# A change to a kernel

A Trainium2 kernel in Tile. Each change is traced through the code before it is run; then its result is given, and at the end why.

## The inputs

From the reference program:

~~~python
kernel_name = 'mk_adaln_d2_jaxref_r8_933ce2'
~~~

The reference program's inputs, by name, type and shape:

~~~text
L0_attn_hidden_states: float32 [1, 1024, 256]
L0_attn_q_a_w: float32 [192, 256]
L0_attn_q_a_ln_w: float32 [192]
L0_attn_q_b_w: float32 [3072, 192]
L0_attn_kv_a_w: float32 [1088, 256]
L0_attn_kv_a_ln_w: float32 [64]
L0_attn_kv_b_w: float32 [4096, 64]
L0_attn_o_w: float32 [256, 2048]
L0_attn_sp_q_w: float32 [256, 256]
L0_attn_sp_k_w: float32 [256, 256]
L0_attn_sp_v_w: float32 [256, 256]
L0_attn_sp_o_w: float32 [256, 256]
L0_attn_gate_w: float32 [2, 256]
L0_attn_gate_b: float32 [2]
L0_ffn_Wg: float32 [8, 256, 256]
L0_ffn_Wu: float32 [8, 256, 256]
L0_ffn_Wd: float32 [8, 256, 256]
L0_ffn_Wr: float32 [256, 8]
L0_ffn_temperature: float32 [1]
L0_c: float32 [1, 256]
L0_wmod: float32 [256, 1536]
L1_attn_Wq: float32 [256, 256]
L1_attn_bq: float32 [256]
L1_attn_Wk: float32 [256, 256]
L1_attn_bk: float32 [256]
L1_attn_Wv: float32 [256, 256]
L1_attn_bv: float32 [256]
L1_attn_Wo: float32 [256, 256]
L1_attn_bo: float32 [256]
L1_ffn_shared_w1: float32 [2, 256, 176]
L1_ffn_shared_b1: float32 [2, 176]
L1_ffn_shared_w2: float32 [2, 176, 256]
L1_ffn_shared_b2: float32 [2, 256]
L1_ffn_routed_w1: float32 [16, 256, 176]
L1_ffn_routed_b1: float32 [16, 176]
L1_ffn_routed_w2: float32 [16, 176, 256]
L1_ffn_routed_b2: float32 [16, 256]
L1_ffn_centroids: float32 [16, 256]
L1_ffn_bias: float32 [16]
L1_c: float32 [1, 256]
L1_wmod: float32 [256, 1536]
~~~

## The kernel

This version passes the check below.

~~~python
from contextlib import ExitStack
import concourse.bass as bass
import concourse.tile as tile
from concourse import mybir
from concourse.masks import make_causal_mask, make_identity
from concourse._compat import with_exitstack
F32 = mybir.dt.float32
BF16 = mybir.dt.bfloat16
AF = mybir.ActivationFunctionType
ALU = mybir.AluOpType
AX = mybir.AxisListType
P = 128
T = 1024
NT = T // P
HID = 256
NH = 16
DN, DR, DV = 128, 64, 128
QR, KVR = 192, 64
PW = 32
NG = NH * PW // P
LN_EPS, RMS_EPS = 1e-5, 1e-6
NE0 = 8
NE1, TOPK1 = 16, 4
FF1 = 176
ZONE_LO, ZONE_HI, ZONE_C = 0.5 - 0.2876820724517809, 0.5, 0.36787944117144233
MASKED = -1e30
@with_exitstack
def adaln_two_layers(ctx: ExitStack, tc: tile.TileContext, a: dict, out: bass.AP):
    nc = tc.nc
    pool = lambda name, bufs=1, **kw: tc.tile_pool(name=name, bufs=bufs, **kw)
    base = ctx.enter_context(pool("base"))
    small = ctx.enter_context(pool("small", 4))
    tmp = ctx.enter_context(pool("tmp", 2))
    psum = ctx.enter_context(pool("psum", 2, space=bass.MemoryType.PSUM))
    sc_tile = lambda: psum.tile([P, T], F32, tag="sc", name="sc")
    mm_tile = lambda: psum.tile([P, 512], F32, tag="mm", name="mm", bufs=4)
    turn = [0]
    def evacuate(dst, src):
        turn[0] ^= 1
        if turn[0]:
            nc.scalar.copy(dst, src)
        else:
            nc.vector.tensor_copy(dst, src)
    x = base.tile([P, NT, HID], F32, name="x")
    xv = a["x"].rearrange("o (t p) d -> p (o t) d", p=P)
    for i in range(2):
        nc.sync.dma_start(x[:, 4 * i : 4 * i + 4, :], xv[:, 4 * i : 4 * i + 4, :])
    cT = base.tile([P, 4], F32, name="cT")
    nc.sync.dma_start(cT[:, 0:2], a["c0"].rearrange("o (k p) -> p (o k)", p=P))
    nc.sync.dma_start(cT[:, 2:4], a["c1"].rearrange("o (k p) -> p (o k)", p=P))
    ident = base.tile([P, P], F32, name="ident")
    make_identity(nc, ident)
    ident16 = base.tile([P, P], BF16, name="ident16")
    nc.vector.tensor_copy(ident16, ident)
    cmask = base.tile([P, P], F32, name="cmask")
    make_causal_mask(nc, cmask, MASKED)
    mask_q = base.tile([P, P], BF16, name="mask_q")
    nc.vector.tensor_copy(mask_q, cmask)
    nc.gpsimd.memset(cmask, 0.0)
    nc.gpsimd.affine_select(
        out=cmask, in_=cmask, compare_op=ALU.is_ge, fill=MASKED, base=0,
        pattern=[[1, P]], channel_multiplier=-1,
    )
    mask_k = base.tile([P, P], BF16, name="mask_k")
    nc.vector.tensor_copy(mask_k, cmask)
    ranks_first = {}
    for n in (NE0, NE1):
        low = base.tile([P, n, n], F32, tag=f"low{n}", name=f"low{n}")
        nc.gpsimd.memset(low, 1.0)
        nc.gpsimd.affine_select(
            out=low, in_=low, compare_op=ALU.is_ge, fill=0.0, base=-1,
            pattern=[[1, n], [-1, n]], channel_multiplier=0,
        )
        ranks_first[n] = low
    cs = base.tile([P, 4], F32, name="cs")
    nc.scalar.activation(cs, cT, AF.Silu)
    one = base.tile([1, 1], F32, name="one")
    nc.vector.memset(one, 1.0)
    modT, gates_bc, by_token = {}, {}, {}
    def modulation(l, between=None):
        with pool(f"wmod{l}") as wmp:
            wm = wmp.tile([P, 2, 6 * HID], F32, name="wm")
            for i in range(3):
                cols = slice(i * 512, (i + 1) * 512)
                nc.sync.dma_start(wm[:, :, cols], a[f"wmod{l}"].rearrange("(k p) m -> p k m", p=P)[:, :, cols])
            if between is not None:
                between()
            crep = wmp.tile([P, 2, P], F32, name="crep")
            nc.vector.tensor_copy(crep, cs[:, 2 * l : 2 * l + 2].unsqueeze(2).to_broadcast([P, 2, P]))
            mrep = wmp.tile([P, 6 * HID], F32, name="mrep")
            yield
            for i in range(3):
                cols = slice(i * 512, (i + 1) * 512)
                ps = mm_tile()
                for k in range(2):
                    nc.tensor.matmul(ps, crep[:, k, :], wm[:, k, cols], start=(k == 0), stop=(k == 1))
                evacuate(mrep[:, cols], ps)
                yield
            pm = mm_tile()
            for i in (0, 1, 2, 3, 6, 7, 8, 9):
                nc.tensor.matmul(
                    pm[:, i : i + 1], mrep[0:1, i * P : (i + 1) * P], one, start=True, stop=True
                )
            mt = base.tile([P, 12], F32, tag=f"modT{l}", name=f"modT{l}")
            for i in (0, 6):
                nc.vector.tensor_copy(mt[:, i : i + 2], pm[:, i : i + 2])
                nc.vector.tensor_scalar_add(mt[:, i + 2 : i + 4], pm[:, i + 2 : i + 4], 1.0)
            modT[l] = mt
            if l == 1:
                by_token["shift"] = base.tile([P, HID], F32, name="shift_bc")
                nc.vector.tensor_copy(by_token["shift"], mrep[:, 3 * HID : 4 * HID])
                by_token["scale"] = base.tile([P, HID], F32, name="scale_bc")
                nc.vector.tensor_scalar_add(by_token["scale"], mrep[:, 4 * HID : 5 * HID], 1.0)
            g = mrep.rearrange("p (h c m) -> p h c m", h=2, c=3)[:, :, 2, :]
            gb = base.tile([P, 512], F32, tag=f"gbc{l}", name=f"gbc{l}")
            by = gb.rearrange("p (h m) -> p h m", h=2)
            nc.vector.tensor_scalar(by, g, 0.0, 2.0, ALU.is_ge, ALU.mult)
            nc.vector.tensor_scalar_add(gb, gb, -1.0)
            nc.vector.scalar_tensor_tensor(g, g, -1.0, g, ALU.mult, ALU.max)
            nc.vector.scalar_tensor_tensor(by, g, 0.25, by, ALU.max, ALU.mult)
            gates_bc[l] = gb
    hT = base.tile([P, 2, T], F32, name="hT")
    def layernorm(l, which, keep=None):
        mt = modT[l]
        s0 = 6 * which
        for i in range(2):
            st = small.tile([P, 4, 6], F32, name="st")
            mv = small.tile([P, 4, 2], F32, name="mv")
            for t in range(4):
                nc.vector.bn_stats(st[:, t, :], x[:, 4 * i + t, :])
                nc.vector.bn_aggr(mv[:, t, :], st[:, t, :])
            rs = small.tile([P, 4], F32, name="rs")
            nc.vector.tensor_scalar_add(rs, mv[:, :, 1], LN_EPS)
            sd = small.tile([P, 4], F32, name="sd")
            nc.scalar.activation(sd, rs, AF.Sqrt)
            rstd = small.tile([P, 4], F32, name="rstd")
            nc.vector.reciprocal(rstd, sd)
            pts = [mm_tile() for _ in range(2)]
            for t in range(4):
                tt = 4 * i + t
                n = tmp.tile([P, HID], F32, name="n") if keep is None else keep[:, tt, :]
                nc.vector.tensor_scalar(
                    n, x[:, tt, :], mv[:, t, 0:1], rstd[:, t : t + 1], ALU.subtract, ALU.mult
                )
                if keep is not None:
                    nc.vector.tensor_mul(n, n, by_token["scale"])
                    nc.vector.tensor_add(n, n, by_token["shift"])
                for k in range(2):
                    nc.tensor.transpose(pts[k][:, t * P : (t + 1) * P], n[:, k * P : (k + 1) * P], ident)
            for k in range(2):
                dst = hT[:, k, i * 512 : (i + 1) * 512]
                if keep is None:
                    nc.scalar.activation(
                        dst, pts[k], AF.Identity,
                        bias=mt[:, s0 + k : s0 + k + 1], scale=mt[:, s0 + 2 + k : s0 + 3 + k],
                    )
                else:
                    evacuate(dst, pts[k])
    def small_weights(wp, ws):
        wt = []
        for name, m in zip(ws, (512, 512, HID)):
            w = wp.tile([P, 2, m], F32, tag=name, name=name)
            nc.sync.dma_start(w, a[name].rearrange("(k p) m -> p k m", p=P))
            wt.append(w)
        return wt
    def small_projections(wt, qkv, put_q, put_k):
        qT = qkv.tile([P, NG, T], F32, name="qT")
        kT = qkv.tile([P, NG, T], F32, name="kT")
        v = qkv.tile([P, NT, NH, PW], F32, name="v")
        nc.gpsimd.memset(v[:, :, :, 16:], 0.0)
        nc.gpsimd.memset(v[:, :, :, 16:17], 1.0)
        ready = set()
        def parts():
            for g in range(NG):
                for dst, w, put in ((kT, wt[1], put_k), (qT, wt[0], put_q)):
                    for i in range(2):
                        ps = mm_tile()
                        for k in range(2):
                            nc.tensor.matmul(
                                ps, w[:, k, g * P : (g + 1) * P], hT[:, k, i * 512 : (i + 1) * 512],
                                start=(k == 0), stop=(k == 1),
                            )
                        put(dst, g, i, ps)
                        if (dst is qT) and i == 1:
                            ready.add(g)
                        yield
            for t in range(NT):
                ps = mm_tile()
                for k in range(2):
                    nc.tensor.matmul(
                        ps[:, :HID], hT[:, k, t * P : (t + 1) * P], wt[2][:, k, :], start=(k == 0), stop=(k == 1)
                    )
                evacuate(v[:, t, :, :16], ps[:, :HID].rearrange("p (h d) -> p h d", d=16))
                yield
        return (qT, kT, v), ready, parts()
    def small_attention(sp, qT, kT, v, causal, ready, fill):
        rows = [slice(PW * j, PW * (j + 1)) for j in range(4)]
        nmp = []
        for i in range(2):
            z = sp.tile([P, 4, 4, PW], F32, tag=f"nmp{i}", name="nmp", bufs=1)
            nc.gpsimd.memset(z, 0.0)
            nmp.append(z)
        units = [(half, g) for half in range(2) for g in range(NG)]
        state = {}
        def first_items(u):
            half, g = units[u]
            items = []
            for qi in range(4):
                qt = 4 * half + qi
                nk = (qt + 1) * P if causal else T
                for c0 in range(0, nk, 512):
                    items.append((qi, c0 // 512, min(nk, c0 + 512) - c0, causal and c0 + 512 >= nk))
            return items
        def first_pair(u, item, pair):
            half, g = units[u]
            qi, c, n, diag = item
            qt = 4 * half + qi
            if "mx" not in state.setdefault(u, {}):
                state[u]["mx"] = sp.tile([P, 4, 2, 4], F32, name="mx", bufs=6)
                if causal and half == 0:
                    nc.gpsimd.memset(state[u]["mx"][:, :, 1, :], MASKED)
            mx = state[u]["mx"]
            sc = sc_tile().rearrange("p (j k) -> p j k", j=2)
            for i in range(2):
                r = rows[2 * pair + i]
                nc.tensor.matmul(
                    sc[:, i, :n], qT[r, g, qt * P : (qt + 1) * P], kT[r, g, c * 512 : c * 512 + n],
                    start=True, stop=not diag,
                )
            yield
            for i in range(2 * diag):
                nc.tensor.matmul(sc[:, i, n - P : n], ident16, mask_q, start=False, stop=True)
            yield
            nc.vector.tensor_reduce(mx[:, qi, c, 2 * pair : 2 * pair + 2], sc[:, :, :n], AX.X, ALU.max)
        def put_maximum(u):
            half, g = units[u]
            z = nmp[u % 2]
            nc.vector.tensor_reduce(
                z[:, :, :, 17], state[u]["mx"].rearrange("p q c j -> p q j c"), AX.X, ALU.max, negate=True
            )
            ps = mm_tile()
            for qi in range(4):
                nc.tensor.transpose(
                    ps[:, qi * P : (qi + 1) * P], z[:, qi, :, :].rearrange("p j d -> p (j d)"), ident
                )
            q2 = sp.tile([P, 512], F32, name="q2", bufs=2)
            nc.vector.tensor_add(q2, qT[:, g, half * 512 : (half + 1) * 512], ps)
            state[u]["q2"] = q2
        def second_pair(u, kc, pair, pt, q0, wide):
            half, g = units[u]
            diag = causal and kc >= 4 * half
            if wide:
                sc = sc_tile().rearrange("p (j k) -> p j k", j=2)
                tiles = [sc[:, i, :] for i in range(2)]
            else:
                tiles = [mm_tile() for _ in range(2)]
            for i, ps in enumerate(tiles):
                r = rows[2 * pair + i]
                nc.tensor.matmul(
                    ps[:, q0:], kT[r, g, kc * P : (kc + 1) * P], state[u]["q2"][r, q0:],
                    start=True, stop=not diag,
                )
            yield
            for ps in tiles if diag else []:
                nc.tensor.matmul(ps[:, q0 : q0 + P], ident16, mask_k, start=False, stop=True)
            yield
            if wide:
                nc.scalar.activation(pt[:, 2 * pair : 2 * pair + 2, q0:], sc[:, :, q0:], AF.Exp)
                return
            for i, ps in enumerate(tiles):
                nc.scalar.activation(pt[:, 2 * pair + i, q0:], ps[:, q0:], AF.Exp)
        def together(*pairs):
            for _ in range(3):
                for it in pairs:
                    next(it, None)
        def over_v(four, p2):
            u, kc0 = steps[four[0]][:2]
            half, g = units[u]
            av = mm_tile()
            for n in four:
                _, kc, _, q0, _ = steps[n]
                pt = pts.pop(n)
                for j in range(4):
                    nc.tensor.matmul(
                        av[PW * j : PW * (j + 1), q0:], v[:, kc, 4 * g + j, :], pt[:, j, q0:],
                        start=(n == four[0]), stop=(n == four[-1]),
                    )
            if kc0 == 0:
                state[u]["cu"] = p2.tile([P, 512], F32, name="cu", bufs=2)
                nc.scalar.copy(state[u]["cu"], av)
            else:
                nc.vector.tensor_add(state[u]["cu"], state[u]["cu"], av)
            return u if steps[four[-1]][2] else None
        def divided(u, p2, nrm):
            half, g = units[u]
            ps = mm_tile()
            for qi in range(4):
                nc.tensor.transpose(ps[:, qi * P : (qi + 1) * P], state[u]["cu"][:, qi * P : (qi + 1) * P], ident)
            by = ps.rearrange("p (q j d) -> p q j d", q=4, d=PW)
            rs = p2.tile([P, 4, 4], F32, name="rs", bufs=2)
            nc.vector.reciprocal(rs, by[:, :, :, 16])
            nc.vector.tensor_mul(
                nrm[:, 4 * half : 4 * half + 4, 4 * g : 4 * g + 4, :],
                by[:, :, :, :16], rs.unsqueeze(3).to_broadcast([P, 4, 4, 16]),
            )
            del state[u]
        steps = []
        for u, (half, g) in enumerate(units):
            nkc = 4 * half + 4 if causal else NT
            for kc in range(nkc):
                steps.append((u, kc, kc == nkc - 1, max(0, kc - 4 * half) * P if causal else 0, nkc))
        pts = {}
        firsts = [(u, item) for u in range(len(units)) for item in first_items(u)]
        ahead = NT + 3
        for u, item in firsts[:ahead]:
            while units[u][1] not in ready:
                next(fill)
            together(first_pair(u, item, 0), first_pair(u, item, 1))
            for _ in range(4):
                next(fill, None)
            if u == 0 and item == first_items(0)[-1]:
                put_maximum(0)
        for _ in fill:
            pass
        p2, nrm = yield
        done = None
        for i in range(len(steps) + 2):
            if i < len(steps):
                u, kc, last, q0, nkc = steps[i]
                pts[i] = p2.tile([P, 4, 512], F32, name="pt", bufs=7)
                now = firsts[i + ahead : i + ahead + 1]
                second = lambda pair: second_pair(u, kc, pair, pts[i], q0, not now)
                if now:
                    for pair in range(2):
                        together(first_pair(*now[0], pair), second(1 - pair))
                else:
                    together(second(0), second(1))
            if i % 4 == 1:
                if i > 4:
                    ended = over_v(range(i - 5, i - 1), p2)
                    if done is not None:
                        divided(done, p2, nrm)
                    done = ended
                if i < len(steps) and kc == nkc - 3 and u + 1 < len(units):
                    put_maximum(u + 1)
        divided(done, p2, nrm)
        yield
    def small_output(sp, nrm, wo, put, bv=None, bo=None):
        cT = sp.tile([P, 4, 512], F32, tag="pt", name="pt", bufs=7).rearrange("p (k i) m -> p k (i m)", k=2)
        for i in range(2):
            for k in range(2):
                ps = mm_tile()
                for q in range(4):
                    nc.tensor.transpose(
                        ps[:, q * P : (q + 1) * P],
                        nrm[:, 4 * i + q, 8 * k : 8 * k + 8, :].rearrange("p h d -> p (h d)"), ident,
                    )
                dst = cT[:, k, i * 512 : (i + 1) * 512]
                if bv is None:
                    evacuate(dst, ps)
                else:
                    nc.scalar.activation(dst, ps, AF.Identity, bias=bv[:, k : k + 1])
        for t in range(NT):
            ps = mm_tile()
            for k in range(2):
                nc.tensor.matmul(
                    ps[:, :HID], cT[:, k, t * P : (t + 1) * P], wo[:, k, :],
                    start=(k == 0), stop=(k == 1 and bo is None),
                )
            if bo is not None:
                nc.tensor.matmul(ps[:, :HID], bo[0], bo[1], start=False, stop=True)
            put(t, ps[:, :HID])
    acc = base.tile([P, NT, HID], F32, name="acc")
    with pool("l0a") as l0, pool("mla") as ml:
        lnw = l0.tile([P, 2], F32, name="lnw")
        gate_b = l0.tile([P, 2], F32, name="gate_b")
        q0T = l0.tile([P, T], F32, name="q0T")
        mixT = l0.tile([P, T], F32, name="mixT")
        gsm = l0.tile([P, NT, 2], F32, name="gsm")
        cos = ml.tile([P, T], F32, name="cos")
        sin = ml.tile([P, T], F32, name="sin")
        scale = (DN + DR) ** -0.5
        wq0 = ml.tile([P, NH, KVR], F32, name="wq0")
        wq1 = ml.tile([P, NH, KVR], F32, name="wq1")
        nc.gpsimd.memset(wq1[64:128], 0.0)
        wvo = ml.tile([P, NH // 2, HID], F32, name="wvo")
        kv32 = ml.tile([P, 4 * NT, KVR], F32, name="kv32")
        def low_rank(lr, wA):
            lg = lr.tile([P, NT, 2], F32, name="lg")
            qa = lr.tile([P, NT, QR + KVR], F32, name="qa")
            sq = lr.tile([P, NT, 2], F32, name="sq")
            junk = lr.tile([P, QR], F32, name="junk")
            for t in range(NT):
                ps = mm_tile()
                for k in range(2):
                    nc.tensor.matmul(
                        ps[:, : QR + KVR + 2], hT[:, k, t * P : (t + 1) * P], wA[:, k, :],
                        start=(k == 0), stop=(k == 1),
                    )
                nc.vector.tensor_copy(qa[:, t, :], ps[:, : QR + KVR])
                nc.vector.tensor_add(lg[:, t, :], ps[:, QR + KVR : QR + KVR + 2], gate_b)
                nc.scalar.activation(junk, qa[:, t, :QR], AF.Square, accum_out=sq[:, t, 0:1])
                nc.scalar.activation(junk[:, :KVR], qa[:, t, QR:], AF.Square, accum_out=sq[:, t, 1:2])
            nc.vector.tensor_scalar(sq[:, :, 0], sq[:, :, 0], 1.0 / QR, RMS_EPS, ALU.mult, ALU.add)
            nc.vector.tensor_scalar(sq[:, :, 1], sq[:, :, 1], 1.0 / KVR, RMS_EPS, ALU.mult, ALU.add)
            sd = lr.tile([P, NT, 2], F32, name="sdq")
            nc.scalar.activation(sd, sq, AF.Sqrt)
            rn = lr.tile([P, NT, 2], F32, name="rn")
            nc.vector.reciprocal(rn, sd)
            yield
            for i in range(2):
                pts = [mm_tile() for _ in range(2)]
                for j in range(4):
                    t = 4 * i + j
                    nc.vector.tensor_scalar_mul(qa[:, t, :QR], qa[:, t, :QR], rn[:, t, 0:1])
                    nc.vector.tensor_scalar_mul(qa[:, t, QR:], qa[:, t, QR:], rn[:, t, 1:2])
                    for k in range(2):
                        nc.tensor.transpose(
                            pts[k][:, j * P : (j + 1) * P], qa[:, t, k * P : (k + 1) * P], ident
                        )
                for k, dst in enumerate((q0T, mixT)):
                    nc.scalar.activation(
                        dst[:, i * 512 : (i + 1) * 512], pts[k], AF.Copy, scale=lnw[:, k : k + 1]
                    )
                yield
            gm = lr.tile([P, NT], F32, name="gm")
            nc.vector.tensor_reduce(gm, lg, AX.X, ALU.max)
            nc.vector.tensor_sub(lg, lg, gm.unsqueeze(2).to_broadcast([P, NT, 2]))
            nc.scalar.activation(gsm, lg, AF.Exp)
            gs = lr.tile([P, NT], F32, name="gs")
            nc.vector.tensor_reduce(gs, gsm, AX.X, ALU.add)
            nc.vector.reciprocal(gs, gs)
            nc.vector.tensor_mul(gsm, gsm, gs.unsqueeze(2).to_broadcast([P, NT, 2]))
        def latents_by_token(ab):
            kvt = ab.tile([P, NT, KVR], F32, name="kvt")
            ps = mm_tile()
            for t in range(NT):
                nc.tensor.transpose(
                    ps[:, t * KVR : (t + 1) * KVR], mixT[64:128, t * P : (t + 1) * P], ident[64:128, 64:128]
                )
            evacuate(kvt, ps.rearrange("p (t m) -> p t m", t=NT))
            by = kv32.rearrange("p (t b) m -> p t b m", b=4)
            for r in range(4):
                for b in range(4):
                    nc.sync.dma_start(by[32 * r : 32 * r + 32, :, b, :], kvt[32 * b : 32 * b + 32])
            yield
        def fold_weights(qn, wkv, wo):
            for m, n in ((slice(0, P), P), (slice(P, QR), 64)):
                for b in range(2):
                    ps = mm_tile()[0:n, :]
                    for i in range(8):
                        h = 8 * b + (i ^ 1)
                        nc.tensor.matmul(
                            ps[:, 64 * i : 64 * i + 64], qn[:, h, m], wkv[:, 0, h, :], start=True, stop=True
                        )
                        if i == 3:
                            yield
                    by = ps.rearrange("p (h m) -> p h m", h=8)
                    if n == P:
                        nc.scalar.mul(wq0[:, 8 * b : 8 * b + 8, :], by, scale)
                    else:
                        nc.scalar.mul(wq1[0:64, 8 * b : 8 * b + 8, :], by, scale)
                    yield
            for b in range(4):
                ps = mm_tile()
                for i in range(2):
                    for j in range(2):
                        h = 4 * b + 2 * i + j
                        nc.tensor.matmul(
                            ps[64 * j : 64 * j + 64, i * HID : (i + 1) * HID],
                            wkv[:, 1, h, :], wo[:, h, :], start=True, stop=True,
                        )
                nc.scalar.copy(wvo[:, 2 * b : 2 * b + 2, :], ps.rearrange("p (i m) -> p i m", i=2))
                yield
        with pool("pat") as pat:
            sp_o = pat.tile([P, 2, HID], F32, name="sp_o")
            kone = pat.tile([P, 1], F32, name="kone")
            def put_q(dst, g, i, ps):
                nc.scalar.mul(dst[:, g, i * 512 : (i + 1) * 512], ps, 0.25)
            def put_k(dst, g, i, ps):
                nc.scalar.activation(dst[:, g, i * 512 : (i + 1) * 512], ps, AF.Identity, bias=kone)
            with pool("absorb") as ab:
                qn = ab.tile([P, NH, QR], F32, name="qn")
                wkv = ab.tile([P, 2, NH, KVR], F32, name="wkv")
                wo = ab.tile([P, NH, HID], F32, name="wo")
                wA = ab.tile([P, 2, QR + KVR + 2], F32, name="wA")
                wt = []
                def loads():
                    nc.sync.dma_start(wA, a["wA"].rearrange("(k p) m -> p k m", p=P))
                    nc.sync.dma_start(lnw, a["lnw"].rearrange("(k p) -> p k", p=P))
                    nc.sync.dma_start(gate_b, a["gate_b"].partition_broadcast(P))
                    nc.sync.dma_start(kone, a["k_one"].rearrange("(p o) -> p o", o=1))
                    wt.extend(small_weights(ab, ("sp_q", "sp_k", "sp_v")))
                    nc.sync.dma_start(qn, a["q_nope"].rearrange("h p m -> p h m"))
                    for i in range(2):
                        nc.sync.dma_start(
                            wkv[:, i], a["kv_b"][:, i * P : (i + 1) * P, :].rearrange("h p m -> p h m")
                        )
                    nc.sync.dma_start(wo, a["o"].rearrange("(h p) m -> p h m", p=P))
                    nc.sync.dma_start(sp_o, a["sp_o"].rearrange("(k p) m -> p k m", p=P))
                    nc.sync.dma_start(cos, a["cos"])
                    nc.sync.dma_start(sin, a["sin"])
                for _ in modulation(0, loads):
                    pass
                layernorm(0, 0)
                with tc.manual_schedule(engines={mybir.EngineType.PE}):
                    qkv, ready, parts = small_projections(wt, pat, put_q, put_k)
                    with pool("lowrank") as lr:
                        low = low_rank(lr, wA)
                        next(low)
                        while 0 not in ready:
                            next(parts)
                        for _ in low:
                            pass
                    def fill():
                        yield from parts
                        yield from latents_by_token(ab)
                        yield from fold_weights(qn, wkv, wo)
                        yield from modulation(1)
                    att = small_attention(pat, *qkv, False, ready, fill())
                    next(att)
            with pool("pat2") as pat2:
                nrm = pat2.tile([P, NT, NH, 16], F32, name="nrm")
                with tc.manual_schedule(engines={mybir.EngineType.PE}):
                    att.send((pat2, nrm))
                small_output(
                    pat2, nrm, sp_o,
                    lambda t, ps: nc.vector.tensor_scalar_mul(acc[:, t, :], ps, gsm[:, t, 1:2]),
                )
        with pool("mla1") as m1, pool("mla2", 2) as m2:
            kf = [[m1.tile([P, T], F32, tag=f"kf{i}{j}", name="kf") for j in range(2)] for i in range(2)]
            for i in range(2):
                nc.gpsimd.tensor_copy(kf[i][0][64:128, :], mixT[64:128, :])
                nc.scalar.copy(kf[i][1][0:64, :], mixT[64:128, :])
            wts, qfs, prs, sums, pts, cxs, bcs, rws, avs = {}, {}, {}, {}, {}, {}, {}, {}, {}
            def turned(dst, at, ps, i, mul):
                cols = slice(i * 512, (i + 1) * 512)
                sw = m2.tile([P, 512], F32, name="sw")
                for s in range(4):
                    src, to = slice(32 * s, 32 * s + 32), slice(32 * (s ^ 1), 32 * (s ^ 1) + 32)
                    nc.scalar.mul(sw[to, :], ps[src, :], mul)
                t1 = m2.tile([P, 512], F32, name="t1")
                nc.vector.scalar_tensor_tensor(t1, ps, mul, cos[:, cols], ALU.mult, ALU.mult)
                nc.gpsimd.tensor_mul(sw, sw, sin[:, cols])
                for j in range(2):
                    pe = slice(64 * j, 64 * j + 64)
                    nc.gpsimd.tensor_add(dst[j][pe, at], t1[pe, :], sw[pe, :])
            def weights_of(p):
                wk = m2.tile([P, 2, P], F32, name="wk")
                nc.sync.dma_start(wk, a["k_pe"][:, p * P : (p + 1) * P].rearrange("(k p) m -> p k m", p=P))
                wpe = m2.tile([P, 2, P], F32, name="wpe")
                nc.sync.dma_start(wpe, a["q_pe"][:, p * P : (p + 1) * P].rearrange("(k p) m -> p k m", p=P))
                wts[p] = (wk, wpe)
            def key_part(p, i):
                cols = slice(i * 512, (i + 1) * 512)
                ps = mm_tile()
                for k in range(2):
                    nc.tensor.matmul(ps, wts[p][0][:, k, :], hT[:, k, cols], start=(k == 0), stop=(k == 1))
                turned(kf[p % 2], cols, ps, i, 1.0)
            def query_part(p, i, turn):
                cols = slice(i * 512, (i + 1) * 512)
                ps = mm_tile()
                if turn:
                    qfs[p, i] = [m2.tile([P, 512], F32, tag=f"qf{j}", name="qf", bufs=3) for j in range(2)]
                    w0, w1 = wts[p][1][:, 0, :], wts[p][1][:, 1, :]
                else:
                    w0 = wq0[:, 2 * p : 2 * p + 2, :].rearrange("p h m -> p (h m)")
                    w1 = wq1[:, 2 * p : 2 * p + 2, :].rearrange("p h m -> p (h m)")
                nc.tensor.matmul(ps, w0, q0T[:, cols], start=True, stop=False)
                nc.tensor.matmul(ps, w1, mixT[:, cols], start=False, stop=True)
                if turn:
                    turned(qfs[p, i], slice(0, 512), ps, i, scale)
                else:
                    nc.scalar.copy(qfs[p, i][1][0:64, :], ps[0:64, :])
                    nc.scalar.copy(qfs[p, i][0][64:128, :], ps[64:128, :])
            units = [(p, i) for p in range(NH // 2) for i in range(2)]
            def scores(n):
                u, t, j = n // 8, n % 8 // 2, n % 2
                p, i = units[u]
                if n % 8 == 0:
                    sums[u] = m2.tile([P, 4, 2], F32, name="ssum", bufs=3)
                sc = sc_tile()
                for k in range(2):
                    c = slice(k * 512, (k + 1) * 512)
                    nc.tensor.matmul(
                        sc[:, c], qfs[p, i][j][:, t * P : (t + 1) * P], kf[p % 2][j][:, c], start=True, stop=True
                    )
                nmax = small.tile([P, 1], F32, name="nmax")
                nc.vector.tensor_reduce(nmax, sc, AX.X, ALU.max, negate=True)
                pr = m2.tile([P, T], F32, name="pr", bufs=3)
                nc.scalar.activation(pr, sc, AF.Exp, bias=nmax, accum_out=sums[u][:, t, j : j + 1])
                prs[n] = pr
            def transposed(n):
                u, t, j = n // 8, n % 8 // 2, n % 2
                if n % 8 == 0:
                    pts[u] = [m2.tile([P, T // 32, P], F32, tag=f"pt{k}", name="pt") for k in range(2)]
                nc.vector.transpose(
                    pts[u][j][:, :, 32 * t : 32 * t + 32], prs.pop(n).rearrange("p (b k) -> p b k", k=32)
                )
            def one_over_sums(u):
                rsum = m2.tile([P, 4, 2], F32, name="rsum")
                nc.vector.reciprocal(rsum, sums.pop(u))
                rws[u] = m1.tile([P, 4, 2, 64], F32, name="rw")
                nc.gpsimd.tensor_copy(rws[u], rsum.unsqueeze(3).to_broadcast([P, 4, 2, 64]))
            def by_latent(u):
                rw = rws.pop(u)
                ps = mm_tile()
                for t in range(4):
                    nc.tensor.transpose(
                        ps[:, t * P : (t + 1) * P], rw[:, t, :, :].rearrange("p j m -> p (j m)"), ident
                    )
                bcs[u] = m1.tile([P, 4, P], F32, name="bc")
                nc.scalar.copy(bcs[u], ps.rearrange("p (t q) -> p t q", t=4))
            def over_latents(u, part):
                n = T // 32 // 4
                if part == 0:
                    avs[u] = [mm_tile() for _ in range(4)]
                pt, av = pts[u], avs[u]
                for b in range(n * part, n * part + n):
                    for r in range(4):
                        row = slice(32 * r, 32 * r + 32)
                        for j in range(2):
                            nc.tensor.matmul(
                                av[r][64 * j : 64 * j + 64, :P], kv32[row, b, :], pt[j][row, b, :],
                                start=(b == 0), stop=(b == 4 * n - 1),
                            )
                if part < 3:
                    return
                del pts[u], avs[u]
                cxs[u] = m2.tile([P, 4, P], F32, name="cx")
                bc = bcs.pop(u)
                for r in range(4):
                    q = slice(32 * r, 32 * r + 32)
                    nc.vector.tensor_mul(
                        cxs[u][:, :, q], av[r][:, :P].rearrange("p (t q) -> p t q", t=4), bc[:, :, q]
                    )
            def out_part(u, t):
                p, i = units[u]
                ps = mm_tile()
                nc.tensor.matmul(ps[:, :HID], cxs[u][:, t, :], wvo[:, p, :], start=True, stop=True)
                nc.vector.scalar_tensor_tensor(
                    acc[:, 4 * i + t, :], ps[:, :HID], gsm[:, 4 * i + t, 0:1], acc[:, 4 * i + t, :],
                    ALU.mult, ALU.add,
                )
            beside = {}
            def at(n, fn, *args):
                beside.setdefault(n, []).append((fn, args))
            for u, (p, i) in enumerate(units):
                n = 8 * u
                at(n + 8, by_latent, u)
                for part in range(4):
                    at(n + 9 + part, over_latents, u, part)
                for t, m in enumerate((14, 15, 16, 16)):
                    at(n + m, out_part, u, t)
                if i == 0:
                    if p + 1 < NH // 2:
                        at(n, weights_of, p + 1)
                if p + 1 < NH // 2:
                    at(n + 5, query_part, p + 1, i, True)
                    at(n + 6, query_part, p + 1, i, False)
                    at(n + (7 if i == 0 else 0), key_part, p + 1, i)
            with tc.manual_schedule(engines={mybir.EngineType.PE}):
                weights_of(0)
                key_part(0, 0)
                query_part(0, 0, True)
                key_part(0, 1)
                query_part(0, 0, False)
                scores(0)
                scores(1)
                query_part(0, 1, True)
                query_part(0, 1, False)
                for n in range(8 * len(units)):
                    if n % 8 == 0 and n:
                        one_over_sums(n // 8 - 1)
                    if n + 2 < 8 * len(units):
                        scores(n + 2)
                    transposed(n)
                    for fn, args in beside.pop(n, []):
                        fn(*args)
                one_over_sums(len(units) - 1)
                for n in sorted(beside):
                    for fn, args in beside[n]:
                        fn(*args)
    def residual(gate):
        for t in range(NT):
            nc.vector.tensor_mul(acc[:, t, :], acc[:, t, :], gate)
            nc.vector.tensor_add(x[:, t, :], x[:, t, :], acc[:, t, :])
    residual(gates_bc[0][:, :HID])
    def by_expert(ap, n):
        return ap.unsqueeze(2).to_broadcast([P, NT, n])
    def top_mask(rt, s, n, k):
        sj = s.unsqueeze(2).to_broadcast([P, NT, n, n])
        se = s.unsqueeze(3).to_broadcast([P, NT, n, n])
        gt = rt.tile([P, NT, n, n], F32, name="gt")
        eq = rt.tile([P, NT, n, n], F32, name="eq")
        nc.vector.tensor_tensor(gt, sj, se, ALU.is_gt)
        nc.vector.tensor_tensor(eq, sj, se, ALU.is_equal)
        nc.vector.tensor_mul(eq, eq, ranks_first[n].unsqueeze(1).to_broadcast([P, NT, n, n]))
        nc.vector.tensor_add(gt, gt, eq)
        mask = rt.tile([P, NT, n], F32, name="mask")
        nc.vector.tensor_reduce(mask, gt, AX.X, ALU.add)
        nc.vector.tensor_scalar(mask, mask, float(k) - 0.5, None, ALU.is_lt)
        return mask
    def normalize(rt, w, n):
        s = rt.tile([P, NT], F32, name="wsum_n")
        nc.vector.tensor_reduce(s, w, AX.X, ALU.add)
        nc.vector.tensor_scalar_max(s, s, 1e-8)
        nc.vector.reciprocal(s, s)
        nc.vector.tensor_mul(w, w, by_expert(s, n))
    def router_sigmoid(rt, w, n, neg):
        ps = mm_tile()
        for t in range(NT):
            for k in range(2):
                nc.tensor.matmul(
                    ps[:, t * n : (t + 1) * n], hT[:, k, t * P : (t + 1) * P], w[:, k, :],
                    start=(k == 0), stop=(k == 1),
                )
        sg = rt.tile([P, NT, n], F32, name="sigm")
        flat = sg.rearrange("p t e -> p (t e)")
        nc.vector.tensor_scalar(flat, ps[:, : NT * n], neg, 87.0, ALU.mult, ALU.min)
        nc.scalar.activation(flat, flat, AF.Exp)
        nc.vector.tensor_scalar_add(flat, flat, 1.0)
        nc.vector.reciprocal(flat, flat)
        return sg
    layernorm(0, 1)
    with pool("l0f") as rt, pool("l0f2", 2) as f2, pool("ew", 3) as ew:
        wr = rt.tile([P, 2, NE0], F32, name="wr")
        nc.sync.dma_start(wr, a["wr"].rearrange("(k p) e -> p k e", p=P))
        tmpr = rt.tile([P, 1], F32, name="tmpr")
        nc.sync.dma_start(tmpr, a["temperature"].partition_broadcast(P))
        nc.vector.reciprocal(tmpr, tmpr)
        shape = [P, NT, NE0]
        nc.vector.tensor_scalar_mul(tmpr, tmpr, -1.0)
        inh = router_sigmoid(rt, wr, NE0, tmpr)
        zone = rt.tile(shape, F32, name="zone")
        nc.vector.tensor_scalar(zone, inh, ZONE_LO, None, ALU.is_ge)
        nc.vector.scalar_tensor_tensor(zone, inh, ZONE_HI, zone, ALU.is_le, ALU.mult)
        dist = rt.tile(shape, F32, name="dist")
        nc.vector.tensor_scalar_add(dist, inh, -ZONE_C)
        nc.vector.scalar_tensor_tensor(dist, dist, -1.0, dist, ALU.mult, ALU.max)
        wts = rt.tile(shape, F32, name="wts")
        nc.scalar.activation(wts, dist, AF.Exp, scale=-1.0 / 0.1)
        fb = rt.tile(shape, F32, name="fb")
        nc.scalar.activation(fb, dist, AF.Exp, scale=-1.0 / 0.3)
        nc.vector.tensor_mul(wts, wts, zone)
        none = rt.tile([P, NT], F32, name="none")
        nc.vector.tensor_reduce(none, wts, AX.X, ALU.add)
        nc.vector.tensor_scalar(none, none, 1e-8, None, ALU.is_lt)
        some = rt.tile([P, NT], F32, name="some")
        nc.vector.tensor_scalar(some, none, -1.0, 1.0, ALU.mult, ALU.add)
        mask = top_mask(rt, fb, NE0, 2)
        nc.vector.tensor_mul(fb, fb, mask)
        normalize(rt, fb, NE0)
        nc.vector.tensor_mul(wts, wts, by_expert(some, NE0))
        nc.vector.tensor_mul(fb, fb, by_expert(none, NE0))
        nc.vector.tensor_add(wts, wts, fb)
        normalize(rt, wts, NE0)
        for e in range(NE0):
            w = ew.tile([P, 3, 2, HID], F32, tag="ew", name="w")
            for i, name in enumerate(("wg", "wu", "wd")):
                nc.sync.dma_start(w[:, i], a[name][e].rearrange("(k p) f -> p k f", p=P))
            he = f2.tile([P, 2, T], F32, name="he")
            for f in range(2):
                for i in range(2):
                    cols = slice(i * 512, (i + 1) * 512)
                    gu = sc_tile()
                    for s in range(2):
                        for k in range(2):
                            nc.tensor.matmul(
                                gu[:, s * 512 : (s + 1) * 512], w[:, s, k, f * P : (f + 1) * P], hT[:, k, cols],
                                start=(k == 0), stop=(k == 1),
                            )
                    sg = f2.tile([P, 512], F32, name="sg", bufs=3)
                    nc.scalar.activation(sg, gu[:, :512], AF.Silu)
                    nc.vector.tensor_mul(he[:, f, cols], gu[:, 512:], sg)
            for t in range(NT):
                ps = mm_tile()
                for f in range(2):
                    nc.tensor.matmul(
                        ps[:, :HID], he[:, f, t * P : (t + 1) * P], w[:, 2, f, :],
                        start=(f == 0), stop=(f == 1),
                    )
                if e == 0:
                    nc.vector.tensor_scalar_mul(acc[:, t, :], ps[:, :HID], wts[:, t, 0:1])
                else:
                    nc.vector.scalar_tensor_tensor(
                        acc[:, t, :], ps[:, :HID], wts[:, t, e : e + 1], acc[:, t, :], ALU.mult, ALU.add
                    )
    residual(gates_bc[0][:, HID:])
    layernorm(1, 0)
    with pool("l1a") as l1:
        bias = l1.tile([P, 2, NG], F32, name="bias")
        nc.sync.dma_start(bias, a["l1_bias"].rearrange("b (g p) -> p b g", p=P))
        bv = l1.tile([P, 2], F32, name="bv")
        nc.sync.dma_start(bv, a["l1_bv"].rearrange("(k p) -> p k", p=P))
        bo = l1.tile([1, HID], F32, name="bo")
        nc.sync.dma_start(bo, a["l1_bo"].rearrange("(o m) -> o m", o=1))
        ones = l1.tile([1, P], F32, name="ones")
        nc.vector.memset(ones, 1.0)
        alibi = a["alibi"].rearrange("(g j) t -> j g t", j=4)
        def put_q(dst, g, i, ps):
            nc.vector.tensor_scalar(
                dst[:, g, i * 512 : (i + 1) * 512], ps, bias[:, 0, g : g + 1], 0.25, ALU.add, ALU.mult
            )
        def put_k(dst, g, i, ps):
            nc.scalar.activation(
                dst[:, g, i * 512 : (i + 1) * 512], ps, AF.Identity, bias=bias[:, 1, g : g + 1]
            )
            if i == 1:
                for j in range(4):
                    nc.sync.dma_start(dst[PW * j + 16 : PW * j + 17, g, :], alibi[j : j + 1, g, :])
        wt = small_weights(l1, ("l1_q", "l1_k", "l1_v"))
        wo = l1.tile([P, 2, HID], F32, name="wo")
        nc.sync.dma_start(wo, a["l1_o"].rearrange("(k p) m -> p k m", p=P))
        nrm = l1.tile([P, NT, NH, 16], F32, name="nrm")
        with tc.manual_schedule(engines={mybir.EngineType.PE}):
            qkv, ready, parts = small_projections(wt, l1, put_q, put_k)
            att = small_attention(l1, *qkv, True, ready, parts)
            next(att)
            att.send((l1, nrm))
        def put(t, ps):
            at = tmp.tile([P, HID], F32, name="at")
            nc.vector.tensor_mul(at, ps, gates_bc[1][:, :HID])
            nc.vector.tensor_add(x[:, t, :], x[:, t, :], at)
        small_output(l1, nrm, wo, put, bv, (ones, bo))
    layernorm(1, 1, keep=acc)
    with pool("l1f") as rt, pool("l1f2", 2) as f2, pool("ew1", 3) as ew, pool(
        "dram", space=bass.MemoryType.DRAM
    ) as dram:
        wr = rt.tile([P, 2, NE1], F32, name="wr")
        nc.sync.dma_start(wr, a["centroids"].rearrange("(k p) e -> p k e", p=P))
        rb = rt.tile([P, NE1], F32, name="rb")
        nc.sync.dma_start(rb, a["route_bias"].partition_broadcast(P))
        b1 = rt.tile([P, 9, 3], F32, name="b1")
        nc.sync.dma_start(b1, a["moe_b1"].rearrange("n c p -> p n c"))
        shape = [P, NT, NE1]
        gat = router_sigmoid(rt, wr, NE1, -1.0)
        nc.vector.tensor_add(gat, gat, rb.unsqueeze(1).to_broadcast(shape))
        mask = top_mask(rt, gat, NE1, TOPK1)
        nc.vector.tensor_mul(gat, gat, mask)
        normalize(rt, gat, NE1)
        gT = rt.tile([NE1, T], F32, name="gT")
        for i in range(2):
            ps = mm_tile()
            for t in range(4):
                nc.tensor.transpose(ps[:NE1, t * P : (t + 1) * P], gat[:, 4 * i + t, :], ident)
            evacuate(gT[:, i * 512 : (i + 1) * 512], ps[:NE1, :])
        gD = dram.tile([NE1, T], F32, name="gD")
        nc.sync.dma_start(gD, gT)
        def gates_of(n):
            g = f2.tile([P, 3, T], F32, name="gate")
            for s in range(2):
                row = gD[2 * n + s, :]
                nc.sync.dma_start(g[:, s, :], row.partition_broadcast(P))
                nc.sync.dma_start(g[64 * s : 64 * s + 64, 2, :], row.partition_broadcast(64))
            return g
        sums = [mm_tile() for _ in range(4)]
        for n in range(9):
            w = ew.tile([P, 3 * 2 * HID], F32, tag="ew", name="w")
            w1 = w[:, :768].rearrange("p (k m) -> p k m", k=2)
            w2 = w[:, 768:].rearrange("p (c m) -> p c m", c=3)
            nc.sync.dma_start(w1, a["moe_w1"][n].rearrange("(k p) m -> p k m", p=P))
            nc.sync.dma_start(w2, a["moe_w2"][n].rearrange("(c p) m -> p c m", p=P))
            g = gates_of(n - 1) if n else None
            he = f2.tile([P, 3, T], F32, name="he1")
            for c in range(3):
                ps = sc_tile()
                for k in range(2):
                    for i in range(2):
                        nc.tensor.matmul(
                            ps[:, i * 512 : (i + 1) * 512], w1[:, k, c * P : (c + 1) * P],
                            hT[:, k, i * 512 : (i + 1) * 512], start=(k == 0), stop=(k == 1),
                        )
                nc.scalar.activation(he[:, c, :], ps, AF.Relu, bias=b1[:, n, c : c + 1])
                if n:
                    nc.vector.tensor_mul(he[:, c, :], he[:, c, :], g[:, c, :])
            for c in range(3):
                for t in range(NT):
                    nc.tensor.matmul(
                        sums[t // 2][:, t % 2 * HID : (t % 2 + 1) * HID],
                        he[:, c, t * P : (t + 1) * P], w2[:, c, :],
                        start=(n == 0 and c == 0 and t % 2 == 0), stop=(n == 8 and c == 2 and t % 2 == 1),
                    )
        ov = out.rearrange("o (t p) d -> p (o t) d", p=P)
        for t in range(NT):
            nc.vector.tensor_add(acc[:, t, :], acc[:, t, :], sums[t // 2][:, t % 2 * HID : (t % 2 + 1) * HID])
            nc.vector.tensor_mul(acc[:, t, :], acc[:, t, :], gates_bc[1][:, HID:])
            nc.vector.tensor_add(x[:, t, :], x[:, t, :], acc[:, t, :])
            if t % 2:
                nc.sync.dma_start(ov[:, t - 1 : t + 1, :], x[:, t - 1 : t + 1, :])
def _tables(np):
    f = np.float32
    inv = (f(1.0) / f(10000.0) ** (np.arange(0, DR, 2, dtype=f) / f(DR))).astype(f)
    ang = np.outer(np.arange(T, dtype=f), inv).astype(f)
    cos, sin = np.cos(ang).astype(f).T, np.sin(ang).astype(f).T
    start = 2.0 ** -(2.0 ** -(np.log2(NH) - 3))
    slopes = np.array([start * start**i for i in range(NH)], f)
    alibi = slopes[:, None] * (np.arange(T, dtype=f) - f(T - 1))[None, :]
    return np.tile(cos, (4, 1)), np.concatenate([-sin, sin, -sin, sin]), alibi.astype(f)
def _laid_out(np, d):
    c = np.ascontiguousarray
    def heads(w):
        w = w.reshape(w.shape[0], NH, 16)
        return c(np.concatenate([w, np.zeros_like(w)], 2).reshape(w.shape[0], NH * PW))
    def head_vector(b, behind=0.0, last=0.0):
        o = np.zeros((NH, PW), np.float32)
        o[:, :16] = b.reshape(NH, 16)
        o[:, 16] = behind
        o[:, 17] = last
        return o.reshape(NH * PW)
    kv_a = d["L0_attn_kv_a_w"]
    q_b = d["L0_attn_q_b_w"].reshape(NH, DN + DR, QR)
    w1 = np.concatenate([d["L1_ffn_shared_w1"], d["L1_ffn_routed_w1"]])
    b1 = np.concatenate([d["L1_ffn_shared_b1"], d["L1_ffn_routed_b1"]])
    w2 = np.concatenate([d["L1_ffn_shared_w2"], d["L1_ffn_routed_w2"]])
    b2 = np.concatenate([d["L1_ffn_shared_b2"], d["L1_ffn_routed_b2"]])
    mw1 = np.zeros((9, HID, 3 * P), np.float32)
    mb1 = np.zeros((9, 3, P), np.float32)
    mw2 = np.zeros((9, 3 * P, HID), np.float32)
    n = FF1 - P
    for s in range(2):
        at = 2 * P + 64 * s
        mw1[:, :, s * P : (s + 1) * P] = w1[s::2, :, :P]
        mw1[:, :, at : at + n] = w1[s::2, :, P:]
        mb1[:, s] = b1[s::2, :P]
        mb1[:, 2, 64 * s : 64 * s + n] = b1[s::2, P:]
        mb1[:, 2, 64 * s + n] = 1.0
        mw2[:, s * P : (s + 1) * P] = w2[s::2, :P]
        mw2[:, at : at + n] = w2[s::2, P:]
        mw2[:, at + n] = b2[s::2]
    cos, sin, alibi = _tables(np)
    return {
        "x": d["L0_attn_hidden_states"],
        "c0": d["L0_c"],
        "c1": d["L1_c"],
        "wmod0": d["L0_wmod"],
        "wmod1": d["L1_wmod"],
        "wA": c(np.concatenate([d["L0_attn_q_a_w"], kv_a[:KVR], d["L0_attn_gate_w"]]).T),
        "lnw": np.concatenate([d["L0_attn_q_a_ln_w"], d["L0_attn_kv_a_ln_w"]]),
        "gate_b": d["L0_attn_gate_b"],
        "sp_q": heads(d["L0_attn_sp_q_w"].T),
        "sp_k": heads(d["L0_attn_sp_k_w"].T),
        "sp_v": c(d["L0_attn_sp_v_w"].T),
        "sp_o": c(d["L0_attn_sp_o_w"].T),
        "k_one": head_vector(np.zeros(HID, np.float32), last=1.0)[:P],
        "q_nope": c(q_b[:, :DN]),
        "q_pe": c(np.concatenate([q_b[:, DN:].reshape(NH * DR, QR).T, np.zeros((2 * P - QR, NH * DR), np.float32)])),
        "kv_b": d["L0_attn_kv_b_w"].reshape(NH, DN + DV, KVR),
        "k_pe": c(kv_a[KVR:].T),
        "o": c(d["L0_attn_o_w"].T),
        "cos": c(cos),
        "sin": c(sin),
        "wg": d["L0_ffn_Wg"],
        "wu": d["L0_ffn_Wu"],
        "wd": d["L0_ffn_Wd"],
        "wr": d["L0_ffn_Wr"],
        "temperature": d["L0_ffn_temperature"],
        "l1_q": heads(d["L1_attn_Wq"]),
        "l1_k": heads(d["L1_attn_Wk"]),
        "l1_v": d["L1_attn_Wv"],
        "l1_o": d["L1_attn_Wo"],
        "l1_bias": np.stack([
            head_vector(d["L1_attn_bq"], behind=4.0), head_vector(d["L1_attn_bk"], last=1.0),
        ]),
        "l1_bv": d["L1_attn_bv"],
        "l1_bo": d["L1_attn_bo"],
        "alibi": alibi,
        "moe_w1": mw1,
        "moe_b1": mb1,
        "moe_w2": mw2,
        "centroids": c(d["L1_ffn_centroids"].T),
        "route_bias": d["L1_ffn_bias"],
    }
def kernel(**inputs):
    import numpy as np
    import concourse.bacc as bacc
    from concourse.bass_utils import run_bass_kernel_spmd as run
    nc = bacc.Bacc("TRN2", target_bir_lowering=False, num_devices=1)
    laid = _laid_out(np, {k: np.asarray(v) for k, v in inputs.items()})
    arrays, aps = {}, {}
    for name, v in laid.items():
        v = np.ascontiguousarray(v)
        arrays[f"in_{name}_dram"] = v
        aps[name] = nc.dram_tensor(
            f"in_{name}_dram", v.shape, mybir.dt.from_np(v.dtype), kind="ExternalInput"
        ).ap()
    out = nc.dram_tensor("out_0_dram", (1, T, HID), F32, kind="ExternalOutput").ap()
    with tile.TileContext(nc) as tc:
        adaln_two_layers(tc, aps, out)
    r = run(nc, [arrays], core_ids=[0])
    return r.results[0]["out_0_dram"]
~~~

## The check

Each version is built for the chip and then run in the instruction-level simulator with its race detector on. The run must end, and the outputs must be finite and agree with the reference within bounds. A version can fail by a data race, a semaphore race, a deadlock, NaN or inf, wrong values, a read of memory that it has not written, or a refusal by the build. The simulator fills memory that was never written with NaN and refuses most reads of bytes that still belong to an earlier tile. Tile gives a tile its slot at its first write; tiles of one tag take their slots in the order in which the code first writes them, while other ready work may be reordered; a deadlock over slots is found when the kernel is built.

## Change 1, to the kernel above

~~~diff
--- before.py
+++ after.py
@@ -63,6 +63,7 @@
     )
     mask_k = base.tile([P, P], BF16, name="mask_k")
     nc.vector.tensor_copy(mask_k, cmask)
+    fold = {}
     ranks_first = {}
     for n in (NE0, NE1):
         low = base.tile([P, n, n], F32, tag=f"low{n}", name=f"low{n}")
@@ -210,6 +211,8 @@
                 nk = (qt + 1) * P if causal else T
                 for c0 in range(0, nk, 512):
                     items.append((qi, c0 // 512, min(nk, c0 + 512) - c0, causal and c0 + 512 >= nk))
+            if causal:
+                items.sort(key=lambda it: (it[2] == 512, it[3] and it[2] == 512, -it[2]))
             return items
         def first_pair(u, item, pair):
             half, g = units[u]
@@ -228,9 +231,7 @@
                     start=True, stop=not diag,
                 )
             yield
-            for i in range(2 * diag):
-                nc.tensor.matmul(sc[:, i, n - P : n], ident16, mask_q, start=False, stop=True)
-            yield
+            yield [(sc[:, i, n - P : n], "q", rows[2 * pair + i]) for i in range(2 * diag)]
             nc.vector.tensor_reduce(mx[:, qi, c, 2 * pair : 2 * pair + 2], sc[:, :, :n], AX.X, ALU.max)
         def put_maximum(u):
             half, g = units[u]
@@ -261,18 +262,21 @@
                     start=True, stop=not diag,
                 )
             yield
-            for ps in tiles if diag else []:
-                nc.tensor.matmul(ps[:, q0 : q0 + P], ident16, mask_k, start=False, stop=True)
-            yield
+            yield [(ps[:, q0 : q0 + P], "k", rows[2 * pair + i]) for i, ps in enumerate(tiles if diag else [])]
             if wide:
                 nc.scalar.activation(pt[:, 2 * pair : 2 * pair + 2, q0:], sc[:, :, q0:], AF.Exp)
                 return
             for i, ps in enumerate(tiles):
                 nc.scalar.activation(pt[:, 2 * pair + i, q0:], ps[:, q0:], AF.Exp)
         def together(*pairs):
-            for _ in range(3):
-                for it in pairs:
-                    next(it, None)
+            for it in pairs:
+                next(it)
+            masks = [m for it in pairs for m in next(it)]
+            for s in range(4 if masks else 0):
+                for dst, mask, r in masks:
+                    nc.tensor.matmul(dst, fold["one"][r, s, :], fold[mask][r, s, :], start=False, stop=(s == 3))
+            for it in pairs:
+                next(it, None)
         def over_v(four, p2):
             u, kc0 = steps[four[0]][:2]
             half, g = units[u]
@@ -810,6 +814,11 @@
                 for j in range(4):
                     nc.sync.dma_start(dst[PW * j + 16 : PW * j + 17, g, :], alibi[j : j + 1, g, :])
         wt = small_weights(l1, ("l1_q", "l1_k", "l1_v"))
+        for name, m in (("one", ident16), ("q", mask_q), ("k", mask_k)):
+            fold[name] = l1.tile([P, 4, P], BF16, tag=f"fold_{name}", name=f"fold_{name}")
+            for j in range(4):
+                for s in range(4):
+                    nc.sync.dma_start(fold[name][PW * j : PW * j + PW, s, :], m[PW * s : PW * s + PW, :])
         wo = l1.tile([P, 2, HID], F32, name="wo")
         nc.sync.dma_start(wo, a["l1_o"].rearrange("(k p) m -> p k m", p=P))
         nrm = l1.tile([P, NT, NH, 16], F32, name="nrm")
~~~

### Trace

1. The diff, hunk by hunk.
- `fold = {}` is a Python dict in the outer function.
- `first_items` sorts its items when `causal`.
- `first_pair` and `second_pair` no longer issue mask matmuls. Each yields a list of (PSUM slice, key, partition slice).
- `together` issues those masks as four matmuls each, K=32, from `fold["one"]` and `fold[mask]`.
- Layer 1 adds three BF16 tiles [128, 4, 128] in pool `l1a`, each filled by 16 sync DMAs.
- No PSUM tag, `bufs` value or hand-written semaphore changes.

2. The sort, with numbers. For half 0 the unsorted items are (0,0,128,T), (1,0,256,T), (2,0,384,T), (3,0,512,T). The keys are (F,F,-128), (F,F,-256), (F,F,-384), (T,T,-512). The new order is qi 2, 1, 0, 3. For half 1, `nk` is 640, 768, 896, 1024. The c=1 items have n = 128, 256, 384, 512 and are diagonal; the c=0 items have n=512 and are not diagonal. The order is 384, 256, 128, then the four c=0 items, then the diagonal 512. The set is unchanged: 4 or 8 items per unit, 48 in all.

3. Does `put_maximum(0)` still come after all of unit 0? The test is `item == first_items(0)[-1]`, which now sorts too, so its last is (3,0,512,True) at index 3 of `firsts`. All eight reduces, two for each of the four items, precede it. Layer 0 skips the sort.

4. Does a later `put_maximum(u + 1)` run before one of its items? At step i the items up to i+11 have been issued.
- u=0: kc=1, i=1, items up to 12; unit 1 is 4..7.
- u=3: i=13, items up to 24; unit 4 is 16..23.
- u=4: kc=5, i=21, items up to 32; unit 5 is 24..31.
- u=6: i=37, items up to 48; unit 7 is 40..47.

The sort only permutes inside a unit, so each complete unit is present at its call.

5. Are all bytes of `mx` written? The tile is created by whichever item comes first, and `"mx" not in state.setdefault(u, {})` does not depend on qi. Half 0 memsets c=1 to MASKED and writes c=0 for qi 0..3. Half 1 writes c=0 and c=1 for all qi. Units still take slots in unit order, so the six buffers rotate as before. Readiness is per g (`while units[u][1] not in ready`), after both halves of qT and kT, so item order within a unit needs no other column to be ready.

6. The generator protocol. The first `next(it)` runs the score matmuls to the bare `yield`. The second returns the list, possibly empty. The third, with default None, runs the reduce or the exp; the wide branch's `return` ends the generator harmlessly. The generators are fresh in every call, so strict `next(it)` cannot meet exhaustion. The comprehensions are evaluated when yielded, so i, n and q0 have the right values. In layer 0 `diag` is False: `range(2 * False)` is empty, `tiles if diag else []` is empty, and `range(4 if masks else 0)` reads nothing from `fold`. That matters because layer 0 runs before `fold` is filled.

7. The mask arithmetic. The DMA writes `fold[name][32j+p, s, :] = m[32s+p, :]`. For row slice r=32j, the matmul at s adds the sum over p of `ident16[32s+p, a] * mask[32s+p, b]`. Over s=0..3 this gives mask[a, b] exactly once. For a=40 only s=1, p=8 contributes; the other passes add 0 × finite = 0. The source values are bf16 (-1e30 rounded), not infinite, so no NaN comes from a zero product. The masked value matches the old one. The keys "q" and "k" are the ones loaded, and `mask_q` goes to the first pass, `mask_k` to the second, as before.

8. Shapes and placement. lhsT [32,128] and rhs [32,128] both start at 32j with the same dtype, and the output is 128 partitions by 128 columns. `sc[:, i, n - P : n]` at n=384 is columns 256..383 of bank i. `ps[:, q0 : q0 + P]` with q0 at most 384 ends at 512. Each stays in one bank.

9. Can two row tiles write one bank at once? The Trainium skill's PSUM page says row tiles that differ must not write one bank × quadrant together, and that Tile leaves two TensorE writes with queue order only. Each score matmul uses `r = rows[2 * pair + i]`, and its mask carries the same `rows[2 * pair + i]`. Bank by bank for `together(first_pair(.., 0), second(1))`: sc bank 0 row tile 0, sc bank 1 row tile 1, first mm tile row tile 2, second mm tile row tile 3. Interleaving s across the four destinations therefore never puts a second row tile in a bank. With `together(second(0), second(1))` in wide form, four banks of two sc tiles get rows 0 to 3. A bank's reuse follows a Vector or Scalar read of the old tile, which is waited on. Had r differed between score and mask, this would have been a collision.

10. Accumulation bits. The score matmul has start=True and stop=not diag, covering all the mask's columns and all four quadrants. The mask passes have start=False and add. Only s=3 sets stop. No other start=True enters that bank before the read, since the tile holds it whole. The reduce and exp are emitted after s=3 in `together`, so the dependency includes the last pass.

11. The fold loads. Source and destination are both bf16, legal on the sync queue; dim 0 alone steps partitions; each is 32 partitions by 128 elements. The 16 DMAs per tile hit disjoint (j, s) blocks and cover everything read. They are traced before `small_attention(l1, ...)`, so each matmul depends on its loads. `ident16`, `mask_q` and `mask_k` are never rewritten after their copies; `cmask` is reused, but the folds do not read it. Overwriting `m` and `name` affects nothing later.

12. Space. Growth is 3 KiB per partition. `l1a` is roughly: q/k/v 48 KiB, pt 56, weights 12, nrm 8, nmp, q2 and cu 12, the rest about 3; with base near 34 and tmp and small near 6, about 182 KiB with the folds, against about 208.

13. Slots under the manual PE order. The sequence of `sc_tile` and `mm_tile` first writes is the same as before: scores of the first pair, scores of the second, then masks, then evacuations. The masks only write tiles that already hold slots, and the evacuations need only PE work already ahead of them. The DMAs that fill `fold` wait on early setup and a free `l1a` region, not on later PE work, so no cycle arises.

14. Weighing. Every suspicion closes. The riskiest new access is the K=32 mask write into a bank opened by a row-tiled score matmul, closed by the identical `rows[2 * pair + i]` in both. Next is the permuted order against `put_maximum`, closed by the counts in step 4. The forecast is a pass.

Verdict before the run: it passes the check (chance of passing: 90 in 100).

### Result

The version passed the check. It also gave the right result on a Trainium2 chip.

## Why change 1 passed

A near version failed with a data race:

~~~text
PsumBankConflict: PSUM bank conflict (core 0): PE WRITE(sc_9549) and the earlier PE WRITE(sc_9549) both use PSUM bank 4, partitions 0-31, and nothing orders them: the earlier instruction is PE instruction #5938 and engine PE is only synchronized with PE instructions through #5930. PSUM collision: two Tensor Engine matmuls from different row tiles (stationary operands at SBUF partitions 0 and 32, tiling mode 32x128) write the same PSUM bank quadrant (partitions 0-127 and 0-127) without ordering. The PE array runs different row tiles of one tiling mode concurrently; on trn2 this is NRT error 1004 (PSUM_COLLISION) at 4 or more fp32 columns per matmul and silently wrong sums at 1-2 columns.
[cut]
~~~

From that version to this one:

~~~diff
--- before.py
+++ after.py
@@ -64,4 +64,5 @@
     mask_k = base.tile([P, P], BF16, name="mask_k")
     nc.vector.tensor_copy(mask_k, cmask)
+    fold = {}
     ranks_first = {}
     for n in (NE0, NE1):
@@ -231,5 +232,5 @@
                 )
             yield
-            yield [(sc[:, i, n - P : n], mask_q) for i in range(2 * diag)]
+            yield [(sc[:, i, n - P : n], "q", rows[2 * pair + i]) for i in range(2 * diag)]
             nc.vector.tensor_reduce(mx[:, qi, c, 2 * pair : 2 * pair + 2], sc[:, :, :n], AX.X, ALU.max)
         def put_maximum(u):
@@ -262,5 +263,5 @@
                 )
             yield
-            yield [(ps[:, q0 : q0 + P], mask_k) for ps in (tiles if diag else [])]
+            yield [(ps[:, q0 : q0 + P], "k", rows[2 * pair + i]) for i, ps in enumerate(tiles if diag else [])]
             if wide:
                 nc.scalar.activation(pt[:, 2 * pair : 2 * pair + 2, q0:], sc[:, :, q0:], AF.Exp)
@@ -273,7 +274,6 @@
             masks = [m for it in pairs for m in next(it)]
             for s in range(4 if masks else 0):
-                for b, (dst, mask) in enumerate(masks):
-                    r = rows[(b + s) % 4]
-                    nc.tensor.matmul(dst, ident16[r, :], mask[r, :], start=False, stop=(s == 3))
+                for dst, mask, r in masks:
+                    nc.tensor.matmul(dst, fold["one"][r, s, :], fold[mask][r, s, :], start=False, stop=(s == 3))
             for it in pairs:
                 next(it, None)
@@ -815,4 +815,9 @@
                     nc.sync.dma_start(dst[PW * j + 16 : PW * j + 17, g, :], alibi[j : j + 1, g, :])
         wt = small_weights(l1, ("l1_q", "l1_k", "l1_v"))
+        for name, m in (("one", ident16), ("q", mask_q), ("k", mask_k)):
+            fold[name] = l1.tile([P, 4, P], BF16, tag=f"fold_{name}", name=f"fold_{name}")
+            for j in range(4):
+                for s in range(4):
+                    nc.sync.dma_start(fold[name][PW * j : PW * j + PW, s, :], m[PW * s : PW * s + PW, :])
         wo = l1.tile([P, 2, HID], F32, name="wo")
         nc.sync.dma_start(wo, a["l1_o"].rearrange("(k p) m -> p k m", p=P))
~~~

The easiest place to break was the mask accumulation, where K=32 matmuls add into a bank that a K=32 score matmul has just opened. The near version used `r = rows[(b + s) % 4]`. Destination b therefore received passes from all four row tiles, so for b=0, s=0 comes from partition 0 and s=1 from partition 32. Its message reports two writes to one `sc` tile, bank 4, from "SBUF partitions 0 and 32, tiling mode 32x128", unordered. It numbers only the earlier of the two writes, PE instruction #5938, so which two matmuls met is not pinned.

Here each destination carries its own `rows[2 * pair + i]`, the same slice as its score matmul, and all four passes use it. The fold copies make that possible: `fold[name][PW * j : PW * j + PW, s, :]` puts block s of the mask on every row group, so K blocks are walked along the free dimension. The sum over s still gives the whole mask. Interleaving then puts different row tiles only in different banks.

The deciding rule stands in the message and in the skill's PSUM page: different row tiles must not write one bank and quadrant together. The original kernel's mask matmul used all 128 rows of `ident16`, so it had no pair of different row tiles of one mode.

The trace in hindsight. Step 9 decided it: it walked each bank, found one row tile per bank, and said that differing slices would collide, which the near version's run bears out. Step 7 supplied the other half, that the four blocks sum to the mask once. No step's conclusion is false, but step 9 credits the PSUM page with the statement that Tile leaves two TensorE writes with queue order only, and that page does not say so. The recount agrees: 48 items, unit 7 at 40..47, and about 182 KiB. At i=37 the bound i+11 is 48, one past the last item, so step 4's "items up to 48" means that all 48 items, 0..47, have been issued. The pass settles, for the simulator, the strict `next(it)`, the sorted order, space and slots; the correct run on the chip supports the bank placement there. Step 13's slot argument about unseen scheduling was a reasoned guess, now borne out.

To carry over. When a full-height PE matmul is split into K=32 passes accumulating in PSUM, list the stationary start partition of every write to each bank and quadrant, the opening matmul included, and check that all those of one tiling mode that nothing orders are the same row tile.
